# Per-slot DMA semaphores for the kept and fetched weight splits of the macaron kernel

A Trainium2 kernel in raw Bass, reviewed for correctness before it was run.

## The reference

~~~python
import numpy as np
import jax
import jax.numpy as jnp
def _softmax(x, axis=-1):
    return jax.nn.softmax(x, axis=axis)
def _gelu(x):
    return jax.nn.gelu(x, approximate=True)
def _silu(x):
    return jax.nn.silu(x)
def _sigmoid(x):
    return jax.nn.sigmoid(x)
def _layernorm(x, axis=-1, eps=1e-05):
    m = jnp.mean(x, axis=axis, keepdims=True)
    v = jnp.var(x, axis=axis, keepdims=True)
    return (x - m) / jnp.sqrt(v + eps)
def _scatter_add(tgt, idx, src, axis=0):
    return tgt.at[idx].add(src)
def _segment_sum(src, seg, n):
    return jax.ops.segment_sum(src, seg, n)
kernel_name = 'mk_macaron_d1_jaxref_r4_948a5a'
def setup_inputs(seed: int=0):
    np.random.seed(seed)
    _w = jnp.asarray
    def _L0_attn_setup():
        import jax, jax.numpy as jnp
        import numpy as np
        B, T, D, K = (4, 512, 512, 4)
        LN_EPS = 1e-05
        def _gated_scan(lam, z):
            b, t, d = z.shape
            k = lam.shape[0]
            a = jnp.broadcast_to(lam.astype(z.dtype), (b, t, d, k))
            zb = jnp.broadcast_to(z[..., None], (b, t, d, k))
            def combine(c1, c2):
                a1, b1 = c1
                a2, b2 = c2
                return (a1 * a2, b2 + a2 * b1)
            _, m = jax.lax.associative_scan(combine, (a, zb), axis=1)
            return m
        key = jax.random.key(seed)
        k_x, k_w = jax.random.split(key, 2)
        x = jax.random.normal(k_x, (B, T, D), dtype=jnp.float32)
        W = jax.random.normal(k_w, (D, D), dtype=jnp.float32) / np.sqrt(D)
        lam0 = jnp.asarray([0.999, 0.99, 0.9, 0.999], dtype=jnp.float32)
        lam_logit = jnp.log(lam0 / (1.0 - lam0))
        eta = jnp.asarray([1.0, 1.0, 1.0, 0.1], dtype=jnp.float32)
        gamma = jnp.ones((D,), dtype=jnp.float32)
        beta = jnp.zeros((D,), dtype=jnp.float32)
        return {'x': x, 'W': W, 'lam_logit': lam_logit, 'eta': eta, 'gamma': gamma, 'beta': beta}
    _L0_attn_in = _L0_attn_setup()
    def _L0_ffn_setup():
        import jax, jax.numpy as jnp
        import numpy as np
        DIM_IN = 512
        DIM_HIDDEN = 2048
        key = jax.random.key(seed)
        k_x, k_g, k_u, k_d = jax.random.split(key, 4)
        s_in = 1.0 / np.sqrt(DIM_IN)
        s_hid = 1.0 / np.sqrt(DIM_HIDDEN)
        x = jax.random.normal(k_x, (4, 512, DIM_IN), dtype=jnp.float32)
        w_gate = jax.random.uniform(k_g, (DIM_HIDDEN, DIM_IN), jnp.float32, -s_in, s_in)
        w_up = jax.random.uniform(k_u, (DIM_HIDDEN, DIM_IN), jnp.float32, -s_in, s_in)
        w_down = jax.random.uniform(k_d, (DIM_IN, DIM_HIDDEN), jnp.float32, -s_hid, s_hid)
        return {'x': x, 'w_gate': w_gate, 'w_up': w_up, 'w_down': w_down}
    _L0_ffn_in = _L0_ffn_setup()
    _d = {'L0_attn_x': _L0_attn_in['x'], 'L0_attn_W': _L0_attn_in['W'], 'L0_attn_lam_logit': _L0_attn_in['lam_logit'], 'L0_attn_eta': _L0_attn_in['eta'], 'L0_attn_gamma': _L0_attn_in['gamma'], 'L0_attn_beta': _L0_attn_in['beta'], 'L0_ffn_w_gate': _L0_ffn_in['w_gate'], 'L0_ffn_w_up': _L0_ffn_in['w_up'], 'L0_ffn_w_down': _L0_ffn_in['w_down']}
    _x0 = _d['L0_attn_x']
    _d['L0_attn_x'] = jax.random.normal(jax.random.fold_in(jax.random.key(seed), 1), (4, 512, 512), dtype=_x0.dtype)
    del _x0
    return _d
def reference(L0_attn_x, L0_attn_W, L0_attn_lam_logit, L0_attn_eta, L0_attn_gamma, L0_attn_beta, L0_ffn_w_gate, L0_ffn_w_up, L0_ffn_w_down):
    def _L0_attn_ref(x, W, lam_logit, eta, gamma, beta):
        import jax, jax.numpy as jnp
        import numpy as np
        B, T, D, K = (4, 512, 512, 4)
        LN_EPS = 1e-05
        def _gated_scan(lam, z):
            b, t, d = z.shape
            k = lam.shape[0]
            a = jnp.broadcast_to(lam.astype(z.dtype), (b, t, d, k))
            zb = jnp.broadcast_to(z[..., None], (b, t, d, k))
            def combine(c1, c2):
                a1, b1 = c1
                a2, b2 = c2
                return (a1 * a2, b2 + a2 * b1)
            _, m = jax.lax.associative_scan(combine, (a, zb), axis=1)
            return m
        lam = jax.nn.sigmoid(lam_logit)
        z = jnp.einsum('btd,ed->bte', x, W)
        m = _gated_scan(lam, z)
        h = z + jnp.einsum('btdk,k->btd', m, eta)
        mu = jnp.mean(h, axis=-1, keepdims=True)
        var = jnp.mean(jnp.square(h - mu), axis=-1, keepdims=True)
        return gamma * (h - mu) * jax.lax.rsqrt(var + LN_EPS) + beta
    def _L0_ffn_ref(x, w_gate, w_up, w_down):
        import jax, jax.numpy as jnp
        import numpy as np
        DIM_IN = 512
        DIM_HIDDEN = 2048
        gate = jnp.einsum('bsd,hd->bsh', x, w_gate)
        up = jnp.einsum('bsd,hd->bsh', x, w_up)
        gated = jax.nn.silu(gate) * up
        return jnp.einsum('bsh,dh->bsd', gated, w_down)
    x = L0_attn_x
    x = x + 0.5 * _L0_ffn_ref(_layernorm(x, axis=-1), L0_ffn_w_gate, L0_ffn_w_up, L0_ffn_w_down)
    x = x + _L0_attn_ref(_layernorm(x, axis=-1), L0_attn_W, L0_attn_lam_logit, L0_attn_eta, L0_attn_gamma, L0_attn_beta)
    x = x + 0.5 * _L0_ffn_ref(_layernorm(x, axis=-1), L0_ffn_w_gate, L0_ffn_w_up, L0_ffn_w_down)
    return x
_drawn_inputs = setup_inputs
def setup_inputs(seed=0):
    import zlib
    import numpy as np
    out = dict(_drawn_inputs(seed))
    spreads = {'L0_attn_gamma': (1.0, 0.2), 'L0_attn_beta': (0.0, 0.1)}
    factors = {}
    for name, (base, spread) in spreads.items():
        noise = np.random.default_rng([zlib.crc32(name.encode()), seed]).standard_normal(out[name].shape)
        drawn = base * np.exp(spread * noise) if base else spread * noise
        out[name] = jnp.asarray(drawn.astype(out[name].dtype))
    for name, factor in factors.items():
        out[name] = (out[name] * factor).astype(out[name].dtype)
    return out
~~~

## The kernel before

This version failed with a semaphore race:

~~~text
SemaphoreRace: Activation (I-725) waits for semaphore $139 gu_stored >= 16, which can be met by SP (I-64) (incremented it to 16) and also by SP (I-69) (incremented it to 32): on hardware the wait may pass after either.
~~~

~~~python
from collections import namedtuple
from contextlib import ExitStack
import concourse.bass as bass
from concourse import mybir
F32 = mybir.dt.float32
F32R = mybir.dt.float32r
ALU = mybir.AluOpType
ACT = mybir.ActivationFunctionType
P = 128
EPS = 1e-5
Step = namedtuple("Step", "p odd t tp beside s sp tile f0 f done last")
def macaron_kernel(nc, x_in, w_ffn_in, w_scan_in, lam_logit_in, eta_in, gamma_in, beta_in, out):
    tiles, tokens, D = x_in.shape
    H = w_ffn_in.shape[0] * P
    K = lam_logit_in.shape[0]
    DT = D // P
    ST = tokens // P
    HT = H // P
    GU = 2 * DT * P
    LAST = HT - 1
    passes = 2 * tiles
    PRE = 2
    SCAN = PRE + ST
    POST = SCAN + DT + 1
    WARM = 16
    AHEAD = 5
    SQ = 32
    assert tokens == 512 and D == 512 and DT == ST == 4 and HT == 16 and tiles == 4 and K == 4
    with ExitStack() as ctx:
        def sb(name, shape, dt=F32):
            return ctx.enter_context(nc.sbuf_tensor(name, shape, dt))
        def sem(name):
            return ctx.enter_context(nc.semaphore(name))
        w_ffn = sb("w_ffn", [P, HT, GU + D])
        w_scan = sb("w_scan", [P, DT * P])
        w_scan_hi = sb("w_scan_hi", [P, DT * P], F32R)
        w_scan_lo = sb("w_scan_lo", [P, DT * P], F32R)
        gu = sb("gu", [P, 2, 2, GU], F32R)
        dn = sb("dn", [P, 2, 2, D], F32R)
        gu_hi, gu_lo = gu[:, :, 0, :], gu[:, :, 1, :]
        dn_hi, dn_lo = dn[:, :, 0, :], dn[:, :, 1, :]
        gu_kept = nc.dram_tensor("gu_kept", [HT, P, 2, GU], F32).ap()
        dn_kept = nc.dram_tensor("dn_kept", [HT, P, 2, D], F32).ap()
        xt_hi = sb("xt_hi", [P, 2, DT, tokens], F32R)
        xt_lo = sb("xt_lo", [P, 2, DT, tokens], F32R)
        hid = sb("hid", [P, 2, tokens])
        hid_hi = sb("hid_hi", [P, 2, tokens], F32R)
        hid_lo = sb("hid_lo", [P, 2, tokens], F32R)
        x_tok = sb("x_tok", [P, tiles * ST, D])
        rows = sb("rows", [P, 2, D])
        row_t = sb("row_t", [P, DT, P])
        scan_sum = sb("scan_sum", [P, tokens])
        scan_tok = sb("scan_tok", [P, ST, D])
        gamma = sb("gamma", [P, D])
        beta = sb("beta", [P, D])
        ident = sb("ident", [P, P])
        lam = sb("lam", [P, K])
        lam_tmp = sb("lam_tmp", [P, 2, K])
        eta = sb("eta", [P, K])
        minus_half = sb("minus_half", [P, ST])
        ln_stats = sb("ln_stats", [P, ST, 6])
        ln_mv = sb("ln_mv", [P, ST, 2])
        ln_ve = sb("ln_ve", [P, ST])
        ln_rstd = sb("ln_rstd", [P, ST])
        post_stats = ln_stats[:, 2, :]
        post_mv = ln_mv[:, 2, :]
        post_ve = ln_ve[:, 2:3]
        post_rstd = ln_rstd[:, 2:3]
        def bank(name):
            return ctx.enter_context(nc.psum_tensor(name, [P, 512], F32))
        gate_ps = bank("gate_ps")
        up_ps = bank("up_ps")
        down_ps = [bank(f"down_ps{q}") for q in range(ST)]
        aux_ps = [bank(f"aux_ps{q}") for q in range(2)]
        def by_tile(ps):
            return ps[:, :].rearrange("p (c n) -> p c n", c=DT)
        def place_blocks(copy, parts, blocks, dst, at, placed):
            blocks = blocks.rearrange("p (c n) -> p c n", n=P)
            for a in parts:
                for b in range(0, P, SQ):
                    last = copy(dst[b:b + SQ, :, at + a:at + a + SQ], blocks[a:a + SQ, :, b:b + SQ])
            last.then_inc(placed, 1)
        def parts(eng, c):
            split = P // 4 if c.beside == "post" and c.s < ST else P // 2
            return range(0, split, SQ) if eng is nc.vector else range(split, P, SQ)
        def place_rows(copy, parts):
            place_blocks(copy, parts, rows[:, 1, :], row_t, 0, blocks_placed)
        def place_sum(copy, parts, j):
            place_blocks(copy, parts, row_t[:, :, :].rearrange("p c n -> p (c n)"), scan_tok, j * P,
                         sum_blocks_placed)
        def turns(c):
            if c.beside in ("ln", "pre"):
                return c.f, c.s
            if c.beside == "post" and c.s > 0:
                return c.f - 1, c.s - 1
            return None
        w_arrived = [sem(f"w_arrived{t}") for t in range(HT)]
        gate0_arrived = sem("gate0_arrived")
        gate0_hi_ready = sem("gate0_hi_ready")
        gate0_lo_ready = sem("gate0_lo_ready")
        last_down_done = sem("last_down_done")
        x0_arrived = [sem(f"x0_arrived{s}") for s in range(ST)]
        x_arrived = {b: sem(f"x_arrived{b}") for b in range(1, tiles)}
        lam_arrived = sem("lam_arrived")
        rows_arrived = sem("rows_arrived")
        w_scan_arrived = sem("w_scan_arrived")
        stored = sem("stored")
        ident_zero = sem("ident_zero")
        ident_ready = sem("ident_ready")
        exp_done = sem("exp_done")
        lam_steps = sem("lam_steps")
        gu_hi_ready = sem("gu_hi_ready")
        gu_lo_ready = sem("gu_lo_ready")
        dn_hi_ready = sem("dn_hi_ready")
        dn_lo_ready = sem("dn_lo_ready")
        gu_stored = sem("gu_stored")
        dn_stored = sem("dn_stored")
        gu_loaded = sem("gu_loaded")
        dn_loaded = sem("dn_loaded")
        gate_done = sem("gate_done")
        up_done = sem("up_done")
        down_done = sem("down_done")
        silu_done = sem("silu_done")
        hid_done = sem("hid_done")
        hid_hi_ready = sem("hid_hi_ready")
        hid_lo_ready = sem("hid_lo_ready")
        y_added = sem("y_added")
        ln_mv_done = sem("ln_mv_done")
        ln_ve_done = sem("ln_ve_done")
        ln_rstd_done = sem("ln_rstd_done")
        row_ready = sem("row_ready")
        blocks_turned = sem("blocks_turned")
        blocks_placed = sem("blocks_placed")
        turned = sem("turned")
        xt_hi_ready = sem("xt_hi_ready")
        xt_lo_ready = sem("xt_lo_ready")
        w_scan_hi_ready = sem("w_scan_hi_ready")
        w_scan_lo_ready = sem("w_scan_lo_ready")
        z_done = sem("z_done")
        z_bank_free = sem("z_bank_free")
        scan_steps = sem("scan_steps")
        sum_blocks_turned = sem("sum_blocks_turned")
        sum_blocks_placed = sem("sum_blocks_placed")
        post_mv_done = sem("post_mv_done")
        post_ve_done = sem("post_ve_done")
        post_rstd_done = sem("post_rstd_done")
        post_steps = sem("post_steps")
        def wait(eng, semaphore, n):
            if isinstance(n, int) and n <= 0:
                return
            eng.wait_ge(semaphore, n)
        def ln_count(f):
            return f - ST + 3
        def walk(eng, step, unroll_first=False):
            def run(t, count, beside, p, odd, tile, f, done, last=False, unroll=False):
                def pair(t, s, tp, n):
                    for u in range(n):
                        step(Step(p, odd, t + u, (tp + u) % 2, beside, s + u, u % 2, tile, f,
                                  f + s + u, done, last))
                if count <= 2 or unroll:
                    for s in range(0, count, 2):
                        pair(t + s, s, t % 2, min(2, count - s))
                else:
                    with eng.Fori(0, count // 2) as k:
                        pair(2 * k + t, 2 * k, t % 2, 2)
            def one_pass(p, odd, kind, tile, f, done, final=False):
                plain = dict(p=p, odd=odd, tile=tile, f=f, done=done)
                first = dict(plain, unroll=unroll_first and isinstance(p, int) and p == 0)
                if kind == "scan":
                    run(0, PRE, "", **first)
                    run(PRE, ST, "pre", **plain)
                    for s in range(DT + 1):
                        step(Step(p, odd, SCAN + s, (SCAN + s) % 2, "scan", s, s % 2, tile, f, f + s,
                                  done, False))
                    for s in range(ST + 1):
                        step(Step(p, odd, POST + s, (POST + s) % 2, "post", s, s % 2, tile, f + ST,
                                  f + ST + s, done, False))
                else:
                    run(0, PRE, "", **first)
                    if kind == "ln":
                        run(PRE, ST, "ln", **first)
                        run(PRE + ST, LAST - 1 - PRE - ST, "", **first)
                    else:
                        run(PRE, LAST - 1 - PRE, "", **first)
                    run(LAST - 1, 1, "", **plain)
                    run(LAST, 1, "", last=final, **plain)
            one_pass(0, 0, "ln", 1, ST, None)
            one_pass(1, 1, "scan", 0, 2 * ST, 0)
            with eng.Fori(1, tiles - 1) as i:
                one_pass(2 * i, 0, "ln", i + 1, 12 * i + 4, i)
                one_pass(2 * i + 1, 1, "scan", i, 12 * i + 8, i - 1)
            one_pass(passes - 2, 0, "scan", tiles - 1, 12 * (tiles - 1) + 4, tiles - 1)
            one_pass(passes - 1, 1, "", None, 12 * tiles, tiles - 2, final=True)
        block = ctx.enter_context(nc.Block())
        @block.sync
        def _(sp):
            x_v = x_in.rearrange("b (s p) d -> b p s d", p=P)
            out_v = out.rearrange("b (s p) d -> b p s d", p=P)
            def load_w(t):
                sp.dma_start(w_ffn[:, t, :], w_ffn_in[t]).then_inc(w_arrived[t], 16)
            def load_x(b):
                sp.dma_start(x_tok[:, b * ST:(b + 1) * ST, :], x_v[b]).then_inc(x_arrived[b], 16)
            def load_w_scan(tile, j):
                wait(sp, w_scan_lo_ready, tile * DT + j)
                sp.dma_start(w_scan[:, :], w_scan_in[j]).then_inc(w_scan_arrived, 16)
            def store(b, p):
                sp.wait_ge(y_added, (p + 1) * ST)
                sp.dma_start(out_v[b], x_tok[:, bass.ds(b * ST, ST), :]).then_inc(stored, 16)
            def keep_gu(t):
                sp.wait_ge(gu_lo_ready, t + 1)
                sp.dma_start(gu_kept[t], gu[:, t % 2, :, :].bitcast(F32)).then_inc(gu_stored, 16)
            def keep_dn(t):
                sp.wait_ge(dn_lo_ready, t + 1)
                sp.dma_start(dn_kept[t], dn[:, t % 2, :, :].bitcast(F32)).then_inc(dn_stored, 16)
            def fetch_gu(t, slot, g):
                sp.wait_ge(up_done, g - 1)
                sp.dma_start(gu[:, slot, :, :].bitcast(F32), gu_kept[t]).then_inc(gu_loaded, 16)
            def fetch_dn(t, slot, g):
                sp.wait_ge(down_done, g - 1)
                sp.dma_start(dn[:, slot, :, :].bitcast(F32), dn_kept[t]).then_inc(dn_loaded, 16)
            def step(c):
                g = c.p * HT + c.t
                if isinstance(c.p, int) and c.p == 0:
                    keep_gu(c.t)
                    keep_dn(c.t)
                    if c.t + AHEAD < HT:
                        load_w(c.t + AHEAD)
                    if c.t == 3:
                        for row, row_in, n in ((eta, eta_in, K), (gamma, gamma_in, D), (beta, beta_in, D)):
                            sp.dma_start(row[:, :], row_in.rearrange("(o d) -> o d", o=1).to_broadcast([P, n])
                                         ).then_inc(rows_arrived, 16)
                    if c.t == 6:
                        for b in range(2, tiles):
                            load_x(b)
                        load_w_scan(0, 0)
                    if c.t == LAST:
                        sp.wait_ge(gu_stored, HT * 16)
                        fetch_gu(0, 0, HT)
                        sp.wait_ge(dn_stored, HT * 16)
                        fetch_dn(0, 0, HT)
                    return
                last = isinstance(c.t, int) and c.t == LAST
                if not c.last:
                    fetch_gu(0 if last else c.t + 1, (c.tp + 1) % 2, g + 1)
                    fetch_dn(0 if last else c.t + 1, (c.tp + 1) % 2, g + 1)
                if c.beside == "scan" and c.s < DT - 1:
                    load_w_scan(c.tile, c.s + 1)
                if isinstance(c.t, int) and c.t == 1 and c.done is not None:
                    store(c.done, c.p - 1)
                if c.beside == "scan" and c.s == DT and not (isinstance(c.tile, int) and c.tile == tiles - 1):
                    load_w_scan(c.tile + 1, 0)
            for s in range(ST):
                sp.dma_start(x_tok[:, s, :], x_v[0, :, s, :]).then_inc(x0_arrived[s], 16)
            sp.dma_start(w_ffn[:, 0, 0:DT * P], w_ffn_in[0, :, 0:DT * P]).then_inc(gate0_arrived, 16)
            sp.dma_start(w_ffn[:, 0, DT * P:GU + D], w_ffn_in[0, :, DT * P:GU + D]).then_inc(w_arrived[0], 16)
            load_w(1)
            load_w(2)
            load_x(1)
            for t in range(3, AHEAD):
                load_w(t)
            walk(sp, step, unroll_first=True)
            for q in range(ST):
                sp.wait_ge(y_added, (passes - 1) * ST + q + 1)
                sp.dma_start(out_v[tiles - 1, :, q, :], x_tok[:, (tiles - 1) * ST + q, :]).then_inc(stored, 16)
            sp.wait_ge(stored, 16 * (tiles - 1 + ST))
        @block.scalar
        def _(act):
            def split_gu(p, t, slot, g):
                act.wait_ge(w_arrived[t], 16)
                wait(act, up_done, g - 1)
                wait(act, gu_stored, (g - 1) * 16)
                act.copy(gu_hi[:, slot, :], w_ffn[:, t, 0:GU]).then_inc(gu_hi_ready, 1)
            def split_first_xt(s):
                act.wait_ge(turned, s + 1)
                act.copy(xt_hi[:, 0, :, s * P:(s + 1) * P], by_tile(down_ps[s])).then_inc(xt_hi_ready, 1)
            def place_part(c):
                if turns(c):
                    act.wait_ge(blocks_turned, turns(c)[0] - ST + 1)
                    place_rows(act.copy, parts(nc.scalar, c))
            def split_xt(c, slot):
                if not turns(c):
                    return
                f, s = turns(c)
                act.wait_ge(blocks_placed, 2 * (f - ST) + 2)
                act.copy(xt_hi[:, slot, :, bass.ds(s * P, P)], row_t[:, :, :]).then_inc(xt_hi_ready, 1)
            def step(c):
                g = c.p * HT + c.t
                if isinstance(c.p, int) and c.p == 0:
                    if c.t < LAST:
                        split_gu(c.p, c.t + 1, (c.tp + 1) % 2, g + 1)
                    wait(act, down_done, g - 1)
                    wait(act, dn_stored, (g - 1) * 16)
                    act.copy(dn_hi[:, c.tp, :], w_ffn[:, c.t, GU:GU + D]).then_inc(dn_hi_ready, 1)
                if c.beside == "post" and c.s == ST:
                    place_part(c)
                    split_xt(c, 1 - c.odd)
                act.wait_ge(gate_done, g + 1)
                wait(act, hid_lo_ready, g - 1)
                act.activation(hid[:, c.tp, :], gate_ps[:, :], ACT.Silu).then_inc(silu_done, 1)
                if c.beside in ("ln", "pre") or (c.beside == "post" and c.s < ST):
                    place_part(c)
                if c.beside == "post" and c.s < ST:
                    split_xt(c, 1 - c.odd)
                if c.beside == "scan" and c.s < DT:
                    act.wait_ge(w_scan_arrived, (c.tile * DT + c.s) * 16 + 16)
                    act.copy(w_scan_hi[:, :], w_scan[:, :]).then_inc(w_scan_hi_ready, 1)
                if c.beside == "scan" and c.s > 0:
                    act.wait_ge(sum_blocks_turned, c.tile * DT + c.s)
                    place_sum(act.copy, parts(nc.scalar, c), c.s - 1)
                act.wait_ge(hid_done, g + 1)
                wait(act, down_done, g - 1)
                act.copy(hid_hi[:, c.tp, :], hid[:, c.tp, :]).then_inc(hid_hi_ready, 1)
                if c.beside in ("ln", "pre"):
                    split_xt(c, 1 - c.odd)
            act.dma_start(lam_tmp[:, 0, :], lam_logit_in.rearrange("(o k) -> o k", o=1).to_broadcast([P, K])
                          ).then_inc(lam_arrived, 16)
            act.wait_ge(lam_arrived, 16)
            act.activation(lam_tmp[:, 1, :], lam_tmp[:, 0, :], ACT.Exp, scale=-1.0).then_inc(exp_done, 1)
            act.wait_ge(gate0_arrived, 16)
            act.copy(gu_hi[:, 0, 0:DT * P], w_ffn[:, 0, 0:DT * P]).then_inc(gate0_hi_ready, 1)
            act.wait_ge(w_arrived[0], 16)
            act.copy(gu_hi[:, 0, DT * P:GU], w_ffn[:, 0, DT * P:GU]).then_inc(gu_hi_ready, 1)
            for s in range(ST):
                split_first_xt(s)
            walk(act, step, unroll_first=True)
        @block.gpsimd
        def _(pool):
            def ln(f, u):
                pool.wait_ge(ln_ve_done, ln_count(f))
                pool.tensor_tensor(ln_rstd[:, u:u + 1], ln_ve[:, u:u + 1], minus_half[:, 0:1], ALU.pow
                                   ).then_inc(ln_rstd_done, 1)
            def post_norm(n):
                pool.wait_ge(post_ve_done, n + 1)
                pool.tensor_tensor(post_rstd[:, :], post_ve[:, :], minus_half[:, 0:1], ALU.pow
                                   ).then_inc(post_rstd_done, 1)
            def split_gu(t, slot, g):
                pool.wait_ge(gu_hi_ready, g + 1)
                pool.tensor_tensor(gu_lo[:, slot, :], w_ffn[:, t, 0:GU], gu_hi[:, slot, :].bitcast(F32),
                                   ALU.subtract).then_inc(gu_lo_ready, 1)
            def step(c):
                g = c.p * HT + c.t
                if c.beside in ("ln", "pre"):
                    ln(c.f, c.sp)
                if c.beside == "post" and c.s < ST:
                    post_norm(c.tile * ST + c.s)
                if isinstance(c.p, int) and c.p == 0:
                    if not (isinstance(c.t, int) and c.t == LAST):
                        split_gu(c.t + 1, (c.tp + 1) % 2, g + 1)
                    pool.wait_ge(dn_hi_ready, g + 1)
                    pool.tensor_tensor(dn_lo[:, c.tp, :], w_ffn[:, c.t, GU:GU + D],
                                       dn_hi[:, c.tp, :].bitcast(F32), ALU.subtract).then_inc(dn_lo_ready, 1)
                if c.beside == "post" and c.s < ST:
                    ln(c.f, c.sp)
                if c.beside == "scan" and c.s < DT:
                    pool.wait_ge(w_scan_hi_ready, c.tile * DT + c.s + 1)
                    pool.tensor_tensor(w_scan_lo[:, :], w_scan[:, :], w_scan_hi[:, :].bitcast(F32),
                                       ALU.subtract).then_inc(w_scan_lo_ready, 1)
            pool.memset(ident[:, :], 0.0).then_inc(ident_zero, 1)
            pool.memset(minus_half[:, :], -0.5).then_inc(ident_zero, 1)
            pool.wait_ge(ident_zero, 2)
            pool.affine_select(out=ident[:, :], in_=ident[:, :], compare_op=ALU.not_equal, fill=1.0, base=0,
                               pattern=[[-1, P]], channel_multiplier=1).then_inc(ident_ready, 1)
            for u in range(0, ST, 2):
                pool.wait_ge(ln_ve_done, u // 2 + 1)
                pool.tensor_tensor(ln_rstd[:, u:u + 2], ln_ve[:, u:u + 2], minus_half[:, u:u + 2], ALU.pow
                                   ).then_inc(ln_rstd_done, 1)
            pool.wait_ge(gate0_hi_ready, 1)
            pool.tensor_tensor(gu_lo[:, 0, 0:DT * P], w_ffn[:, 0, 0:DT * P], gu_hi[:, 0, 0:DT * P].bitcast(F32),
                               ALU.subtract).then_inc(gate0_lo_ready, 1)
            pool.wait_ge(gu_hi_ready, 1)
            pool.tensor_tensor(gu_lo[:, 0, DT * P:GU], w_ffn[:, 0, DT * P:GU],
                               gu_hi[:, 0, DT * P:GU].bitcast(F32), ALU.subtract).then_inc(gu_lo_ready, 1)
            walk(pool, step)
        @block.vector
        def _(dve):
            def stats(f, u, x):
                dve.bn_stats(ln_stats[:, u, :], x)
                dve.drain()
                dve.bn_aggr(ln_mv[:, u, :], ln_stats[:, u, :]).then_inc(ln_mv_done, 1)
                dve.wait_ge(ln_mv_done, f + 1)
                dve.tensor_scalar(ln_ve[:, u:u + 1], ln_mv[:, u, 1:2], EPS, None, ALU.add).then_inc(ln_ve_done, 1)
            def norm(f, u, x, row):
                dve.wait_ge(ln_rstd_done, ln_count(f))
                dve.tensor_scalar(row, x, ln_mv[:, u, 0:1], ln_rstd[:, u:u + 1], ALU.subtract,
                                  ALU.mult).then_inc(row_ready, 1)
            def turn_blocks(f):
                dve.wait_ge(row_ready, f + 1)
                dve.wait_ge(xt_hi_ready, f)
                dve.transpose(rows[:, 1, :], rows[:, 0, :]).then_inc(blocks_turned, 1)
                dve.drain()
            def split_first_xt(s):
                dve.wait_ge(xt_hi_ready, s + 1)
                dst = slice(s * P, (s + 1) * P)
                dve.tensor_tensor(xt_lo[:, 0, :, dst], by_tile(down_ps[s]),
                                  xt_hi[:, 0, :, dst].bitcast(F32), ALU.subtract).then_inc(xt_lo_ready, 1)
            def split_xt(c, slot):
                if not turns(c):
                    return
                f, s = turns(c)
                dve.wait_ge(xt_hi_ready, f + 1)
                dst = bass.ds(s * P, P)
                dve.tensor_tensor(xt_lo[:, slot, :, dst], row_t[:, :, :],
                                  xt_hi[:, slot, :, dst].bitcast(F32), ALU.subtract).then_inc(xt_lo_ready, 1)
            def scan(c):
                n = c.tile * DT + c.s
                z = aux_ps[c.sp][:, :]
                total = scan_sum[:, :]
                def m(k):
                    return dve.tensor_tensor_scan(rows[:, k % 2, :], lam[:, k:k + 1].to_broadcast([P, tokens]),
                                                  z, 0.0, ALU.mult, ALU.add)
                def add(k, to):
                    return dve.scalar_tensor_tensor(total, rows[:, k % 2, :], eta[:, k:k + 1], to, ALU.mult,
                                                    ALU.add)
                dve.wait_ge(rows_arrived, 48)
                dve.wait_ge(z_done, n + 1)
                m(0).then_inc(scan_steps, 1)
                m(1).then_inc(scan_steps, 1)
                dve.wait_ge(scan_steps, n * 6 + 1)
                add(0, z).then_inc(scan_steps, 1)
                dve.wait_ge(scan_steps, n * 6 + 3)
                m(2).then_inc(scan_steps, 1)
                add(1, total).then_inc(scan_steps, 1)
                dve.wait_ge(scan_steps, n * 6 + 5)
                m(3).then_inc(z_bank_free, 1)
                add(2, total).then_inc(scan_steps, 1)
                dve.wait_ge(z_bank_free, n + 1)
                dve.wait_ge(scan_steps, n * 6 + 6)
                add(3, total)
                dve.drain()
                wait(dve, sum_blocks_placed, 2 * n)
                dve.transpose(row_t[:, :, :].rearrange("p c n -> p (c n)"), total).then_inc(sum_blocks_turned, 1)
                dve.drain()
                place_sum(dve.tensor_copy, parts(nc.vector, c), c.s)
            def post(c):
                n = c.tile * ST + c.s
                if c.s < ST:
                    x = x_tok[:, c.tile * ST + c.s, :]
                    dve.wait_ge(sum_blocks_placed, (c.tile + 1) * 2 * DT)
                    dve.bn_stats(post_stats[:, :], scan_tok[:, c.s, :])
                    dve.drain()
                    dve.bn_aggr(post_mv[:, :], post_stats[:, :]).then_inc(post_mv_done, 1)
                    dve.wait_ge(post_mv_done, n + 1)
                    dve.tensor_scalar(post_ve[:, :], post_mv[:, 1:2], EPS, None, ALU.add).then_inc(post_ve_done, 1)
                if c.s > 0:
                    norm(c.f - 1, 1 - c.sp, x_tok[:, c.tile * ST + c.s - 1, :], rows[:, 0, :])
                    turn_blocks(c.f - 1)
                if c.s < ST:
                    dve.scalar_tensor_tensor(rows[:, 0, :], scan_tok[:, c.s, :], post_mv[:, 0:1], gamma[:, :],
                                             ALU.subtract, ALU.mult).then_inc(post_steps, 1)
                if c.s > 0:
                    place_rows(dve.tensor_copy, parts(nc.vector, c))
                if c.s < ST:
                    dve.wait_ge(post_steps, n * 3 + 1)
                    dve.wait_ge(post_rstd_done, n + 1)
                    dve.scalar_tensor_tensor(rows[:, 0, :], rows[:, 0, :], post_rstd[:, 0:1], beta[:, :],
                                             ALU.mult, ALU.add).then_inc(post_steps, 1)
                    dve.wait_ge(post_steps, n * 3 + 2)
                    dve.tensor_tensor(x, x, rows[:, 0, :], ALU.add).then_inc(post_steps, 1)
            def add_y(p, b):
                dve.wait_ge(down_done, (p + 1) * HT)
                for q in range(ST):
                    x = x_tok[:, b * ST + q, :]
                    dve.scalar_tensor_tensor(x, down_ps[q][:, :], 0.5, x, ALU.mult, ALU.add).then_inc(y_added, 1)
            def step(c):
                g = c.p * HT + c.t
                if c.beside == "ln":
                    for b in (1,) if isinstance(c.p, int) and c.p == 0 else range(2, tiles):
                        dve.wait_ge(x_arrived[b], 16)
                if c.beside == "post":
                    post(c)
                if c.beside == "pre":
                    dve.drain()
                if c.beside in ("ln", "pre"):
                    x = x_tok[:, c.tile * ST + c.s, :]
                    stats(c.f, c.sp, x)
                    norm(c.f, c.sp, x, rows[:, 0, :])
                    turn_blocks(c.f)
                    place_rows(dve.tensor_copy, parts(nc.vector, c))
                if c.beside == "post" and c.s == ST:
                    split_xt(c, 1 - c.odd)
                dve.wait_ge(silu_done, g + 1)
                dve.wait_ge(up_done, g + 1)
                dve.tensor_tensor(hid[:, c.tp, :], hid[:, c.tp, :], up_ps[:, :], ALU.mult).then_inc(hid_done, 1)
                if c.beside == "post" and c.s < ST:
                    dve.drain()
                    stats(c.f, c.sp, x_tok[:, c.tile * ST + c.s, :])
                    split_xt(c, 1 - c.odd)
                dve.wait_ge(hid_hi_ready, g + 1)
                wait(dve, down_done, g - 1)
                dve.tensor_tensor(hid_lo[:, c.tp, :], hid[:, c.tp, :], hid_hi[:, c.tp, :].bitcast(F32),
                                  ALU.subtract).then_inc(hid_lo_ready, 1)
                if isinstance(c.t, int) and c.t == 0 and c.done is not None:
                    add_y(c.p - 1, c.done)
                if c.beside in ("ln", "pre"):
                    split_xt(c, 1 - c.odd)
                if c.beside == "scan" and c.s < DT:
                    scan(c)
            def first_stats(u):
                for s in (u, u + 1):
                    dve.wait_ge(x0_arrived[s], 16)
                    dve.bn_stats(ln_stats[:, s, :], x_tok[:, s, :])
                dve.drain()
                for s in (u, u + 1):
                    dve.bn_aggr(ln_mv[:, s, :], ln_stats[:, s, :]).then_inc(ln_mv_done, 1)
                dve.wait_ge(ln_mv_done, u + 2)
                dve.tensor_scalar(ln_ve[:, u:u + 2], ln_mv[:, u:u + 2, 1], EPS, None, ALU.add
                                  ).then_inc(ln_ve_done, 1)
            def first_norm(u):
                dve.wait_ge(ln_rstd_done, u // 2 + 1)
                for s in (u, u + 1):
                    dve.tensor_scalar(scan_tok[:, s, :], x_tok[:, s, :], ln_mv[:, s, 0:1], ln_rstd[:, s:s + 1],
                                      ALU.subtract, ALU.mult).then_inc(row_ready, 1)
            for u in range(0, ST, 2):
                first_stats(u)
            for u in range(0, ST, 2):
                first_norm(u)
            for s in range(ST):
                split_first_xt(s)
            dve.wait_ge(exp_done, 1)
            dve.tensor_scalar(lam_tmp[:, 0, :], lam_tmp[:, 1, :], 1.0, None, ALU.add).then_inc(lam_steps, 1)
            dve.wait_ge(lam_steps, 1)
            dve.reciprocal(lam[:, :], lam_tmp[:, 0, :]).then_inc(lam_steps, 1)
            dve.wait_ge(lam_steps, 2)
            walk(dve, step)
            for q in range(ST):
                x = x_tok[:, (tiles - 1) * ST + q, :]
                dve.wait_ge(last_down_done, q + 1)
                dve.scalar_tensor_tensor(x, down_ps[q][:, :], 0.5, x, ALU.mult, ALU.add).then_inc(y_added, 1)
        @block.tensor
        def _(pe):
            def three(dst, a_hi, a_lo, b_hi, b_lo, start, stop):
                pe.matmul(dst, a_hi, b_hi, start=start, stop=False)
                pe.matmul(dst, a_hi, b_lo, start=False, stop=False)
                return pe.matmul(dst, a_lo, b_hi, start=False, stop=stop)
            def turn(f, row, ps):
                pe.wait_ge(row_ready, f + 1)
                for c in range(DT):
                    last = pe.transpose(ps[:, c * P:(c + 1) * P], row[:, c * P:(c + 1) * P], ident[:, :])
                last.then_inc(turned, 1)
            def down(slot, g, start, stop, split_here=False, final=False):
                pe.wait_ge(hid_lo_ready, g + 1)
                if split_here:
                    pe.wait_ge(dn_lo_ready, g + 1)
                else:
                    pe.wait_ge(dn_loaded, (g + 1 - HT) * 16)
                for q in range(ST):
                    a = slice(q * P, (q + 1) * P)
                    last = three(down_ps[q][:, :], hid_hi[:, slot, a], hid_lo[:, slot, a], dn_hi[:, slot, :],
                                 dn_lo[:, slot, :], start, stop)
                    if final:
                        last.then_inc(last_down_done, 1)
                if not final:
                    last.then_inc(down_done, 1)
            def step(c):
                g = c.p * HT + c.t
                at = c.t if isinstance(c.t, int) else None
                first = at == 0 and isinstance(c.p, int) and c.p == 0
                if at == 0 and not first:
                    pe.wait_ge(xt_hi_ready, c.f0)
                for base, dst, free, done in ((0, gate_ps, silu_done, gate_done),
                                              (DT * P, up_ps, hid_done, up_done)):
                    if first and dst is gate_ps:
                        pe.wait_ge(gate0_lo_ready, 1)
                    elif isinstance(c.p, int) and c.p == 0:
                        pe.wait_ge(gu_lo_ready, g + 1)
                    else:
                        pe.wait_ge(gu_loaded, (g + 1 - HT) * 16)
                    wait(pe, free, g)
                    w = [slice(base + k * P, base + (k + 1) * P) for k in range(DT)]
                    if at == 0 and dst is gate_ps:
                        part = tokens // 2 if first else tokens
                        for a in range(0, tokens, part):
                            cols = slice(a, a + part)
                            if first:
                                pe.wait_ge(xt_hi_ready, (a + part) // P)
                            for k in range(DT):
                                for gu in (gu_hi, gu_lo):
                                    pe.matmul(dst[:, cols], gu[:, c.tp, w[k]], xt_hi[:, c.odd, k, cols],
                                              start=k == 0 and gu is gu_hi, stop=False)
                            pe.wait_ge(xt_lo_ready, (a + part) // P if first else c.f0)
                            for k in range(DT):
                                last = pe.matmul(dst[:, cols], gu_hi[:, c.tp, w[k]], xt_lo[:, c.odd, k, cols],
                                                 start=False, stop=k == DT - 1)
                    else:
                        for k in range(DT):
                            last = three(dst[:, :], gu_hi[:, c.tp, w[k]], gu_lo[:, c.tp, w[k]],
                                         xt_hi[:, c.odd, k, :], xt_lo[:, c.odd, k, :], k == 0, k == DT - 1)
                    last.then_inc(done, 1)
                if at == 0:
                    if c.done is not None:
                        down((c.tp + 1) % 2, g - 1, False, True, isinstance(c.p, int) and c.p == 1)
                else:
                    if at == 1:
                        wait(pe, y_added, c.p * ST)
                    down((c.tp + 1) % 2, g - 1, at == 1, False, isinstance(c.p, int) and c.p == 0)
                if c.beside == "scan" and c.s < DT:
                    unit = c.tile * DT + c.s
                    if c.sp == 0:
                        pe.wait_ge(xt_lo_ready, c.f0 + ST)
                    pe.wait_ge(w_scan_lo_ready, unit + 1)
                    wait(pe, z_bank_free, unit - 1)
                    for k in range(DT):
                        a = slice(k * P, (k + 1) * P)
                        last = three(aux_ps[c.sp][:, :], w_scan_hi[:, a], w_scan_lo[:, a],
                                     xt_hi[:, 1 - c.odd, k, :], xt_lo[:, 1 - c.odd, k, :], k == 0, k == DT - 1)
                    last.then_inc(z_done, 1)
            pe.wait_ge(ident_ready, 1)
            for _ in range(WARM):
                pe.matmul(gate_ps[:, 0:P], ident[:, :], ident[:, :], start=True, stop=True)
            for f in range(ST):
                turn(f, scan_tok[:, f, :], down_ps[f])
            walk(pe, step)
            down(LAST % 2, passes * HT - 1, False, True, final=True)
def kernel(**inputs):
    import numpy as np
    import concourse.bacc as bacc
    from concourse.bass_utils import run_bass_kernel_spmd
    def tiles_of(w):
        r, f = w.shape
        return w.reshape(r // P, P, f // P, P).transpose(0, 3, 2, 1)
    x = np.ascontiguousarray(inputs["L0_attn_x"])
    gate = tiles_of(np.asarray(inputs["L0_ffn_w_gate"]))
    up = tiles_of(np.asarray(inputs["L0_ffn_w_up"]))
    down = np.asarray(inputs["L0_ffn_w_down"])
    n = gate.shape[0]
    w_ffn = np.concatenate([gate.reshape(n, P, -1), up.reshape(n, P, -1), down.T.reshape(n, P, -1)], axis=2)
    w_scan = tiles_of(np.asarray(inputs["L0_attn_W"]))
    arrays = {
        "x_in": x,
        "w_ffn_in": np.ascontiguousarray(w_ffn),
        "w_scan_in": np.ascontiguousarray(w_scan.reshape(w_scan.shape[0], P, -1)),
        "lam_logit_in": np.ascontiguousarray(inputs["L0_attn_lam_logit"]),
        "eta_in": np.ascontiguousarray(inputs["L0_attn_eta"]),
        "gamma_in": np.ascontiguousarray(inputs["L0_attn_gamma"]),
        "beta_in": np.ascontiguousarray(inputs["L0_attn_beta"]),
    }
    nc = bacc.Bacc("TRN2", target_bir_lowering=False, num_devices=1, dynamic_dma_scratch_size=1024)
    args = [nc.dram_tensor(name, a.shape, F32, kind="ExternalInput").ap() for name, a in arrays.items()]
    out = nc.dram_tensor("out", x.shape, F32, kind="ExternalOutput").ap()
    macaron_kernel(nc, *args, out)
    r = run_bass_kernel_spmd(nc, [arrays], core_ids=[0])
    return r.results[0]["out"]
~~~

## The change

The kernel splits the FFN weights into hi and lo F32R parts once, in pass 0, stores both parts in DRAM, and fetches them back into two-slot SBUF buffers for passes 1 to 7. The change gives each slot its own completion semaphore for stores and for loads (`gu_stored`, `dn_stored`, `gu_loaded`, `dn_loaded`), so two DMAs in flight never share a count. Wait values are recomputed as the number of uses of that slot, on the Activation, SP and PE sides.

~~~diff
--- before.py
+++ after.py
@@ -112,12 +112,12 @@
         gu_hi_ready = sem("gu_hi_ready")
         gu_lo_ready = sem("gu_lo_ready")
         dn_hi_ready = sem("dn_hi_ready")
         dn_lo_ready = sem("dn_lo_ready")
-        gu_stored = sem("gu_stored")
-        dn_stored = sem("dn_stored")
-        gu_loaded = sem("gu_loaded")
-        dn_loaded = sem("dn_loaded")
+        gu_stored = [sem(f"gu_stored{u}") for u in range(2)]
+        dn_stored = [sem(f"dn_stored{u}") for u in range(2)]
+        gu_loaded = [sem(f"gu_loaded{u}") for u in range(2)]
+        dn_loaded = [sem(f"dn_loaded{u}") for u in range(2)]
         gate_done = sem("gate_done")
         up_done = sem("up_done")
         down_done = sem("down_done")
         silu_done = sem("silu_done")
@@ -207,18 +207,18 @@
                 sp.wait_ge(y_added, (p + 1) * ST)
                 sp.dma_start(out_v[b], x_tok[:, bass.ds(b * ST, ST), :]).then_inc(stored, 16)
             def keep_gu(t):
                 sp.wait_ge(gu_lo_ready, t + 1)
-                sp.dma_start(gu_kept[t], gu[:, t % 2, :, :].bitcast(F32)).then_inc(gu_stored, 16)
+                sp.dma_start(gu_kept[t], gu[:, t % 2, :, :].bitcast(F32)).then_inc(gu_stored[t % 2], 16)
             def keep_dn(t):
                 sp.wait_ge(dn_lo_ready, t + 1)
-                sp.dma_start(dn_kept[t], dn[:, t % 2, :, :].bitcast(F32)).then_inc(dn_stored, 16)
+                sp.dma_start(dn_kept[t], dn[:, t % 2, :, :].bitcast(F32)).then_inc(dn_stored[t % 2], 16)
             def fetch_gu(t, slot, g):
                 sp.wait_ge(up_done, g - 1)
-                sp.dma_start(gu[:, slot, :, :].bitcast(F32), gu_kept[t]).then_inc(gu_loaded, 16)
+                sp.dma_start(gu[:, slot, :, :].bitcast(F32), gu_kept[t]).then_inc(gu_loaded[slot], 16)
             def fetch_dn(t, slot, g):
                 sp.wait_ge(down_done, g - 1)
-                sp.dma_start(dn[:, slot, :, :].bitcast(F32), dn_kept[t]).then_inc(dn_loaded, 16)
+                sp.dma_start(dn[:, slot, :, :].bitcast(F32), dn_kept[t]).then_inc(dn_loaded[slot], 16)
             def step(c):
                 g = c.p * HT + c.t
                 if isinstance(c.p, int) and c.p == 0:
                     keep_gu(c.t)
@@ -233,11 +233,13 @@
                         for b in range(2, tiles):
                             load_x(b)
                         load_w_scan(0, 0)
                     if c.t == LAST:
-                        sp.wait_ge(gu_stored, HT * 16)
+                        for u in range(2):
+                            sp.wait_ge(gu_stored[u], HT // 2 * 16)
                         fetch_gu(0, 0, HT)
-                        sp.wait_ge(dn_stored, HT * 16)
+                        for u in range(2):
+                            sp.wait_ge(dn_stored[u], HT // 2 * 16)
                         fetch_dn(0, 0, HT)
                     return
                 last = isinstance(c.t, int) and c.t == LAST
                 if not c.last:
@@ -267,9 +269,9 @@
         def _(act):
             def split_gu(p, t, slot, g):
                 act.wait_ge(w_arrived[t], 16)
                 wait(act, up_done, g - 1)
-                wait(act, gu_stored, (g - 1) * 16)
+                wait(act, gu_stored[slot], t // 2 * 16)
                 act.copy(gu_hi[:, slot, :], w_ffn[:, t, 0:GU]).then_inc(gu_hi_ready, 1)
             def split_first_xt(s):
                 act.wait_ge(turned, s + 1)
                 act.copy(xt_hi[:, 0, :, s * P:(s + 1) * P], by_tile(down_ps[s])).then_inc(xt_hi_ready, 1)
@@ -288,9 +290,9 @@
                 if isinstance(c.p, int) and c.p == 0:
                     if c.t < LAST:
                         split_gu(c.p, c.t + 1, (c.tp + 1) % 2, g + 1)
                     wait(act, down_done, g - 1)
-                    wait(act, dn_stored, (g - 1) * 16)
+                    wait(act, dn_stored[c.tp], c.t // 2 * 16)
                     act.copy(dn_hi[:, c.tp, :], w_ffn[:, c.t, GU:GU + D]).then_inc(dn_hi_ready, 1)
                 if c.beside == "post" and c.s == ST:
                     place_part(c)
                     split_xt(c, 1 - c.odd)
@@ -541,9 +543,9 @@
                 pe.wait_ge(hid_lo_ready, g + 1)
                 if split_here:
                     pe.wait_ge(dn_lo_ready, g + 1)
                 else:
-                    pe.wait_ge(dn_loaded, (g + 1 - HT) * 16)
+                    pe.wait_ge(dn_loaded[slot], (g - HT - slot + 2) * 8)
                 for q in range(ST):
                     a = slice(q * P, (q + 1) * P)
                     last = three(down_ps[q][:, :], hid_hi[:, slot, a], hid_lo[:, slot, a], dn_hi[:, slot, :],
                                  dn_lo[:, slot, :], start, stop)
@@ -563,9 +565,9 @@
                         pe.wait_ge(gate0_lo_ready, 1)
                     elif isinstance(c.p, int) and c.p == 0:
                         pe.wait_ge(gu_lo_ready, g + 1)
                     else:
-                        pe.wait_ge(gu_loaded, (g + 1 - HT) * 16)
+                        pe.wait_ge(gu_loaded[c.tp], (g - HT - c.tp + 2) * 8)
                     wait(pe, free, g)
                     w = [slice(base + k * P, base + (k + 1) * P) for k in range(DT)]
                     if at == 0 and dst is gate_ps:
                         part = tokens // 2 if first else tokens
~~~

## The check

The check is the build for the chip, then a run in the instruction-level simulator with its race detector on. The run must end, and the outputs must be finite and agree with the reference within bounds. The ways it can end:

A. it passes
B. a data race: two accesses to the same memory (SBUF, PSUM or DRAM) that nothing orders, a PSUM bank conflict among them
C. a semaphore race: a wait that different increments can meet, or an increment or clear that is not ordered with a wait and can change what the wait sees
D. deadlock or hang: instructions wait on each other for ever, whether the build finds the cycle, the simulator stops, or the run times out
E. NaN or inf turns up in an output or on the way
F. wrong values: finite, but they differ from the reference by more than the check allows
G. a read of memory that was never written or still holds another tile's data, or an access out of bounds
H. the build refuses the kernel: no space, an operand or instruction that the hardware rules do not allow, or a check of the builder such as low-precision accumulation
I. the chip stops the program with an error

## The review, before the run

**Changed semaphores, stores.** `keep_gu(t)` increments `gu_stored[t % 2]`. Activation waits `gu_stored[slot] >= t // 2 * 16` before refilling the slot: t=2 needs 16 on slot 0, t=3 needs 16 on slot 1, t=15 needs 112 on slot 1. The next store of that slot follows through `gu_hi_ready`, Pool and `gu_lo_ready`, so only one store per semaphore is in flight. The `dn` chain has the same shape. Activation unrolls pass 0, so `c.t // 2` is a plain integer. At `LAST`, SP waits `HT // 2 * 16` = 128 on both slots, which is 8 stores each. Safe.

**Changed semaphores, loads.** PE waits `(g - HT - c.tp + 2) * 8`. This gives 16 for g=16, 16 for g=17 and 32 for g=18. The final `down` at g=127 needs 896 = 56*16, and slot 1 gets 56 fetches. `fetch_gu` waits `up_done >= g - 1`, so PE has consumed the slot's previous fetch before the next is issued. `fetch_dn` does the same through `down_done`. Safe.

**Slot and DRAM reuse.** `fetch_gu(0, 0, HT)` follows all 16 stores and `up_done >= 15`. `fetch_dn(0, 0, HT)` follows `down_done >= 15`. `gu_kept` and `dn_kept` are fully written before they are read.

**Progress.** SP step g waits for `up(g-1)` and `down(g-1)`, which need only fetches issued in earlier SP steps. No cycle found. `w_scan` loads are serialized by `w_scan_lo_ready`.

**Space and build.** SBUF totals about 222.8 KiB against 223, and the previous version already reached the simulator with these tensors. Four more semaphores stay under the 256 on the core, of which some are reserved.

**Scratch and numerics.** `rows`, `row_t`, `scan_tok` and `xt_*` are ordered by `xt_hi_ready`, `blocks_placed`, `sum_blocks_placed` and `gate_done`. The three-product split arithmetic is unchanged.

**Least trusted: the output stores.** SP runs `if isinstance(c.t, int) and c.t == 1 and c.done is not None: store(c.done, c.p - 1)`. Every pass from 1 to 7 has a `done`: 0, 1, 0, 2, 1, 3, 2. The store therefore also fires after a tile's first FFN, in passes 1, 2, 4 and 6, when its x is still intermediate.

In pass 1, `store(0, 0)` waits `y_added >= 4` and starts a DMA that reads `x_tok[:, 0:4, :]`. At t=11 of the same pass, `post` runs `dve.tensor_tensor(x, x, rows[:, 0, :], ALU.add)` on those tiles.

The DMA's completion goes only to `stored`, and nothing waits on `stored` until SP's last line. DVE waits on no semaphore that this DMA's end feeds. Later fetches on the same queue do not help, because the Trainium skill's DMA page ("DMA: Bandwidth & Descriptors") says completion is not FIFO per issuing engine. The DMA's read and the Vector write are therefore unordered.

Pass 3 then writes `out_v[0]` again with no wait on the pass 1 store, a second unordered pair in DRAM.

The final wait confirms the mismatch. `16 * (tiles - 1 + ST)` is 112, meant for 3 + 4 stores, but 7 + 4 stores raise `stored` to 176. Store 7 and the four final stores can each help meet 112, which is the same kind of semaphore race as before. That wait comes at the very end, after the `x_tok` conflict.

The previous run stopped in pass 0, so it says nothing about these stores. In-order simulated values would probably be right, so the detector is what should stop the run.

A 0.10, B 0.74, C 0.09, D 0.03, E 0.005, F 0.02, G 0.005, H 0.005, I 0.005

Forecast: B.

## The result

The version failed with a semaphore race.

~~~text
SemaphoreRace: The program ends on core 0 but no engine of the core is ordered after these semaphore increments. Wait for each on core 0 before the program ends (a plain Pool drain also waits for Pool's own DMAs):
  semaphore $130 stored: SP (I-692) (incremented it to 128), SP (I-694) (incremented it to 144), SP (I-696) (incremented it to 160), SP (I-698) (incremented it to 176)
~~~

## The repair

A later version passed the same check. Against the failing version:

~~~diff
--- before.py
+++ after.py
@@ -247,7 +247,7 @@
                     fetch_dn(0 if last else c.t + 1, (c.tp + 1) % 2, g + 1)
                 if c.beside == "scan" and c.s < DT - 1:
                     load_w_scan(c.tile, c.s + 1)
-                if isinstance(c.t, int) and c.t == 1 and c.done is not None:
+                if isinstance(c.t, int) and c.t == 1 and c.odd and not (isinstance(c.p, int) and c.p == 1):
                     store(c.done, c.p - 1)
                 if c.beside == "scan" and c.s == DT and not (isinstance(c.tile, int) and c.tile == tiles - 1):
                     load_w_scan(c.tile + 1, 0)
~~~

## Why

**The lines.** In SP's `step`, the condition `if isinstance(c.t, int) and c.t == 1 and c.done is not None:` guards `store(c.done, c.p - 1)`. SP ends with `sp.wait_ge(stored, 16 * (tiles - 1 + ST))`, which is 16 * 7 = 112. That figure allows for three stores in the walk and four final ones.

**The count.** Pass 0 returns early and has no `done`. `walk` gives passes 1 to 7 the `done` values 0, 1, 0, 2, 1, 3, 2, so the condition holds once in each of them. `done` marks the tile whose FFN result `add_y` is adding, after the first FFN as well as the second, so it does not mean "this tile is finished". The walk therefore makes seven stores, not three, and these alone bring `stored` to 7 * 16 = 112.

The four stores after `walk` then raise it to 128, 144, 160 and 176. These are the four increments the tool lists, and 176 / 16 = 11 stores. The last wait is met by the walk's seventh store, and nothing waits for the final four. Hence "The program ends on core 0 but no engine of the core is ordered after these semaphore increments."

**What the change has to do with it.** Nothing. The condition and the last wait stand unaltered in the version before. The shared `gu_stored` count was reported first there. With per-slot semaphores this run reported none of those waits and complained only about the program's end.

**The repair.** The new condition is `c.odd and not (isinstance(c.p, int) and c.p == 1)`. `c.odd` removes passes 2, 4 and 6, and the second term removes pass 1. Passes 3, 5 and 7 remain and store finished tiles 0, 1 and 2. Three plus four stores make 112, so the unchanged wait now needs every store.

This is a cure: the four dropped stores wrote intermediate x that a later store overwrites. Raising the wait to 176 would restore the order at the end but keep those useless writes (not run). The repair leaves the per-slot semaphores alone, and that version passed.

**Not settled.** The tool named no data race between the early stores and the later writes of `x_tok` or `out_v`. The repair deletes those stores, so its pass does not show whether the pairs were ordered.

A reason to think them ordered stands in the Trainium skill's page "DMA: Bandwidth & Descriptors". A completion increment lands only after every earlier write from its SDMA engine. The early stores and the later fetches both have 128 partitions outermost, so by that page's rule both use all 16 engines. PE waits for such fetches before the later Vector work can run. Whether the detector reasons this way is not shown.

## On a chip

It could do harm: SP may finish while the four final stores, which hold the finished rows of tile 3, are still in flight, and `out` could then keep the intermediate rows written in pass 6. The skill's DMA page says only the full semaphore count means the data has landed, and the code waits for 112 of 176. Whether the runtime drains the queues before the host reads `out` is not shown.

## The review in hindsight

The review named the cause but chose another letter. It listed the seven `done` values, quoted the last wait, and worked out 112 against 176, which is the tool's number. It then gave B 0.74 and C 0.09.

The step that looks wrong is "Later fetches on the same queue do not help, because the Trainium skill's DMA page ("DMA: Bandwidth & Descriptors") says completion is not FIFO per issuing engine." The page illustrates that with a later DMA on one engine behind an earlier one on sixteen. The partition counts of `x_tok`, `gu` and `dn` were not checked. All are 128, and by the page's rule for k both DMAs use every engine, so a fetch's full count follows the earlier store's writes.

It also misdescribed the semaphore fault: "Store 7 and the four final stores can each help meet 112". Seven stores are exactly 112, and each final store comes after its part of PE's last `down`, which starts only after a wait for fetches queued behind store 7. The plain reading was that the wait is already met and the last four increments go unawaited. That mismatch follows from counting alone, whereas the `x_tok` race rested on a doubtful claim about order.

## What to carry to other kernels

For every completion semaphore, count the increments over all passes and compare the total with the last wait. If the total is larger, the last DMAs may go unawaited at the end of the program. When a failing run stopped early, count the code behind the stop afresh, since the repair of one semaphore shows nothing about the others. Before calling two DMAs of one queue unordered, work out how many engines each uses and whether anything waits for the later one's full count. Sharing a queue is not an order in itself: when writing a kernel, wait on the first DMA's own semaphore.
